# A change to a kernel

A Trainium2 kernel in raw Bass. Each change is traced through the code before it is run; then its result is given, and at the end why.

## The inputs

The reference program's inputs, by name, type and shape:

~~~text
L0_attn_a_x: float32 [16, 512, 256]
L0_attn_a_Wq: float32 [256, 256]
L0_attn_a_bq: float32 [256]
L0_attn_a_Wk: float32 [256, 256]
L0_attn_a_bk: float32 [256]
L0_attn_a_Wv: float32 [256, 256]
L0_attn_a_bv: float32 [256]
L0_attn_a_phase_bias: float32 [256]
L0_attn_b_hormone_vectors: float32 [2, 64]
L0_attn_b_norm_w: float32 [256]
L0_attn_b_in_proj_w: float32 [256, 1024]
L0_attn_b_conv_w: float32 [512, 4]
L0_attn_b_conv_b: float32 [512]
L0_attn_b_x_proj_w: float32 [512, 96]
L0_attn_b_dt_proj_w: float32 [64, 512]
L0_attn_b_dt_proj_b: float32 [512]
L0_attn_b_A_log: float32 [512, 16]
L0_attn_b_D: float32 [512]
L0_attn_b_out_proj_w: float32 [512, 256]
L0_ffn_expert_weights: float32 [2048, 2]
L0_ffn_expert_indices: int32 [2048, 2]
L0_ffn_w1_A: float32 [512, 256]
L0_ffn_w1_B: float32 [512, 1024]
L0_ffn_w2_A: float32 [512, 1024]
L0_ffn_w2_B: float32 [512, 256]
~~~

## The kernel

This version passes the check below. Parts that the changes do not touch are left out, as marked.

~~~python
import concourse.bass as bass
from concourse import mybir
from contextlib import ExitStack
import math
import numpy as np
F32 = mybir.dt.float32
I32 = mybir.dt.int32
F32R = mybir.dt.float32r
ALU = mybir.AluOpType
ACT = mybir.ActivationFunctionType
P = 128
EPS = 1e-5
class Step:
    def __init__(self, base, j, items):
        self.base, self.j, self.items = base, j, items
    def has(self, o):
        return not isinstance(self.base, int) or 0 <= 2 * self.base + self.j + o < self.items
    def reuses(self, o):
        return not isinstance(self.base, int) or 2 * self.base + self.j + o >= 2
    def item(self, o):
        return 2 * self.base + (self.j + o)
    def half(self, o):
# ... lines 23 to 25 left out
def run_steps(eng, emit, items, ahead, after=0):
# ... lines 27 to 34 left out
def attention(nc, x, wqkT, wvT, bqk, bv, phase, inv_wl, ident, x1):
    NB, S, D = x.shape
# ... lines 37 to 42 left out
    with ExitStack() as ctx:
        def sb(name, shape, dt=F32):
            return ctx.enter_context(nc.sbuf_tensor("a_" + name, shape, dt))
# ... lines 46 to 110 left out
        def rows(t, b):
            return t[bass.ds(b, 1), :, :].rearrange("a (t p) d -> p (a t) d", p=P)
        block = ctx.enter_context(nc.Block())
        @block.sync
        def _(sp):
# ... lines 116 to 122 left out
            def emit(st):
                if st.has(3):
                    h, n = st.half(3), st.turn(3)
# ... lines 126 to 128 left out
                if st.has(0):
                    h, n = st.half(0), st.turn(0)
# ... lines 131 to 140 left out
        def _(pool):
            nc.gpsimd.memset(neg_half[:, :], -0.5).then_inc(consts_set, 1)
            pool.wait_ge(consts_set, 1)
            def emit(st):
                if st.has(3):
                    h = st.half(3)
# ... lines 147 to 149 left out
                if st.has(1):
                    h, b = st.half(1), st.item(1)
                    pool.wait_ge(trig_high, 2 * b + 1)
                    nc.gpsimd.tensor_tensor(trig_lo[h][:, 0:NF, :], trig[:, 0:NF, :],
                                            trig_hi[h][:, 0:NF, :].bitcast(F32), ALU.subtract).then_inc(sin_low, 1)
            run_steps(pool, emit, NB, 3)
        @block.vector
        def _(dve):
# ... lines 158 to 163 left out
            nc.vector.tensor_tensor(w_lo[:, :, :], w_raw, w_hi[:, :, :].bitcast(F32),
                                    ALU.subtract).then_inc(w_split, 1)
# ... lines 166 to 168 left out
            def emit(st):
                if st.has(0):
                    h, b = st.half(0), st.item(0)
                    dve.wait_ge(trig_high, 2 * b + 2)
                    nc.vector.tensor_tensor(trig_lo[h][:, NF:2 * NF, :], trig[:, NF:2 * NF, :],
                                            trig_hi[h][:, NF:2 * NF, :].bitcast(F32),
                                            ALU.subtract).then_inc(cos_low, 1)
                if st.has(1):
                    h, n, b = st.half(1), st.turn(1), st.item(1)
# ... lines 178 to 190 left out
                    nc.vector.tensor_scalar(turns[:, :, :], turns[:, :, :], MAGIC, None,
                                            ALU.subtract).then_inc(reduced, 1)
# ... lines 193 to 204 left out
                if st.has(2):
                    h, n = st.half(2), st.turn(2)
# ... lines 207 to 212 left out
                    for k in range(KT):
                        dve.wait_ge(xT_high, KT * b + k + 1)
                        nc.vector.tensor_tensor(xT_lo[h][:, k, :], ps_t[k][:, :], xT_hi[h][:, k, :].bitcast(F32),
                                                ALU.subtract).then_inc(xT_copied, 1)
                if st.has(3):
                    h, n, b = st.half(3), st.turn(3), st.item(3)
# ... lines 219 to 228 left out
                if st.has(0):
                    h, n, b = st.half(0), st.turn(0), st.item(0)
# ... lines 231 to 242 left out
                if st.has(3):
                    h, n, b = st.half(3), st.turn(3), st.item(3)
# ... lines 245 to 247 left out
                    for t in range(TT):
                        ins = nc.vector.tensor_scalar(xn[h][:, t, :], xin[h][:, t, :], mv[h][:, t, 0:1],
                                                      rstd[h][:, t:t + 1], ALU.subtract, ALU.mult)
# ... lines 251 to 253 left out
        def _(act):
            act.wait_ge(shift_set, 5)
            def emit(st):
# ... lines 257 to 265 left out
                if st.has(0):
                    h, n, b = st.half(0), st.turn(0), st.item(0)
# ... lines 268 to 273 left out
                if st.has(1):
                    h, n, b = st.half(1), st.turn(1), st.item(1)
# ... lines 276 to 286 left out
                    nc.scalar.activation(trig_hi[h][:, 0:NF, :], trig[:, 0:NF, :], ACT.Copy)\
                        .then_inc(trig_high, 1)
                    act.wait_ge(trig_in_used, 3 * b + 3)
                    nc.scalar.activation(trig_hi[h][:, NF:2 * NF, :], trig[:, NF:2 * NF, :], ACT.Copy)\
# ... lines 291 to 293 left out
        def _(pe):
# ... lines 295 to 300 left out
            def emit(st):
                if st.has(1):
                    h, b = st.half(1), st.item(1)
# ... lines 304 to 306 left out
                    for f in range(NF):
                        r = take(st, f)
                        for i, (wp, xp, k) in enumerate(parts):
# ... lines 310 to 312 left out
                    for v in range(2):
                        r = take(st, NF + v)
                        for u in range(2):
                            t = 2 * v + u
                            for i, (wp, xp, k) in enumerate(parts):
# ... lines 318 to 321 left out
                if st.has(0):
                    h, n, b = st.half(0), st.turn(0), st.item(0)
# ... lines 324 to 328 left out
                    for t in range(TT):
                        if t >= 2:
                            pe.wait_ge(probs_ready, TT * b + t - 1)
                        for i, (keys, queries, f) in enumerate(steps):
# ... lines 333 to 335 left out
                if st.has(2):
                    h, b = st.half(2), st.item(2)
# ... lines 338 to 345 left out
                if st.has(0):
                    h, b = st.half(0), st.item(0)
# ... lines 348 to 359 left out
ROUTE = {}
def expert_ffn(nc, tag, x, weights, indices, experts, w1aT, w1b, w2aT, w2b, ident):
    D = x.shape[2]
    TOK, TOPK = weights.shape
    ER, FF = w1b.shape
    E = experts.shape[1]
    R = ER // E
    TS = 256
    HS = TS // P
    NT, KT, FT = TOK // P, D // P, FF // P
    NC = TOPK * NT
# ... lines 371 to 376 stand in the diff
    xf = x.rearrange("b s d -> (b s) d")
    first = "slots" not in ROUTE
    if first:
        ROUTE["slots"] = nc.dram_tensor("r_slots", [P, NH], I32, kind="Internal").ap()
        ROUTE["places"] = nc.dram_tensor("r_places", [P, NC], I32, kind="Internal").ap()
        ROUTE["owner"] = nc.dram_tensor("r_owner", [1, MT], I32, kind="Internal").ap()
    held = []
    y_rows = nc.dram_tensor(tag + "y_rows", [MT * TS, D], F32, kind="Internal").ap()
    with ExitStack() as ctx:
        def sb(name, shape, dt=F32):
            return ctx.enter_context(nc.sbuf_tensor(tag + name, shape, dt))
        def sem(name):
            held.append(nc.alloc_semaphore(tag + name))
            return held[-1]
        def psum(name, shape):
            return ctx.enter_context(nc.psum_tensor(tag + name, shape, F32))
        id_sb = sb("ident", [P, P])
        g_w = sb("g_w", [P, NT, TOPK])
        slots = sb("slots", [P, NH], I32)
# ... lines 396 to 402 stand in the diff
        ps_up = [psum(f"ps_up{q}", [P, QF, TS]) for q in range(2)]
        ps_t = psum("ps_t", [P, KT, TS])
        ps_a = psum("ps_a", [P, 2, TS])
        ps_c = psum("ps_c", [P, 2, TS])
        ps_y = psum("ps_y", [P, HS, D])
        r_loaded = sem("r_loaded")
        w_loaded = sem("w_loaded")
        up_loaded = sem("up_loaded")
        down_loaded = sem("down_loaded")
        s_ranked, s_high, s_split, s_downed = sem("s_ranked"), sem("s_high"), sem("s_split"), sem("s_downed")
        x_loaded = sem("x_loaded")
# ... lines 414 to 418 left out
        a_full, a_high, a_ready = sem("a_full"), sem("a_high"), sem("a_ready")
        up_done, gelu_done, down_done = sem("up_done"), sem("gelu_done"), sem("down_done")
        c_ready = sem("c_ready")
        y_full, y_ready = sem("y_full"), sem("y_ready")
        y_stored = [sem(f"y_stored{r}") for r in range(2)]
        y_got = [sem(f"y_got{g}") for g in range(NT // YG)]
        weighed, added = sem("weighed"), sem("added")
        stored = sem("stored")
        def load_weights(sp):
            for k in range(KT):
                for half in range(2):
# ... lines 430 to 437 stand in the diff
                    .then_inc(down_loaded, 16)
        if first:
            with ExitStack() as one:
                r_step, r_pairs, r_list, r_stored = (sem(n) for n in ("r_step", "r_pairs", "r_list", "r_stored"))
                def rt(name, shape, dt=F32):
                    return one.enter_context(nc.sbuf_tensor(tag + "r_" + name, shape, dt))
                ex_sb = rt("experts", [P, E])
                g_i = rt("g_i", [P, NT, TOPK], I32)
                g_f = rt("g_f", [P, NT, TOPK])
                hit = rt("hit", [P, TOPK, NT, E])
                ones = rt("ones", [P, P])
                zero_first = rt("zero_first", [P, E, NC])
                run = rt("run", [P, P])
                before_p = rt("before_p", [P, P])
                count = rt("count", [P, E, NC])
                upto = rt("upto", [P, E, NC])
                tiles = rt("tiles", [P, E])
                ends = rt("ends", [P, E])
                base = rt("base", [P, E])
                place_e = rt("place_e", [P, NC, E])
# ... lines 458 to 463 left out
                passed = rt("passed", [P, MT, E])
# ... lines 465 to 478 left out
                def _(dve):
# ... lines 480 to 488 left out
                    nc.vector.tensor_tensor(before_p[:, :], run[:, :], id_sb[:, :], ALU.subtract).then_inc(r_step, 1)
                    for k in range(TOPK):
                        nc.vector.tensor_tensor(hit[:, k, :, :], ex_sb[:, :].unsqueeze(1).to_broadcast([P, NT, E]),
                                                g_f[:, :, k:k + 1].to_broadcast([P, NT, E]),
# ... lines 493 to 497 left out
                    nc.vector.tensor_copy(count[:, :, :], ps_c[:, 0, 0:NC * E].rearrange("p (c e) -> p e c", e=E))\
# ... lines 499 to 505 left out
                    nc.vector.tensor_scalar(tiles[:, :], upto[:, :, NC - 1], 1.0 / TS, 0.5 - 0.5 / TS,
# ... lines 507 to 510 left out
                    nc.vector.tensor_scalar(tiles[:, :], tiles[:, :], MAGIC, None, ALU.subtract).then_inc(r_step, 1)
                    dve.wait_ge(r_step, 14)
                    nc.vector.tensor_tensor_scan(ends[:, :], ones[:, 0:E], tiles[:, :], 0.0, ALU.mult,
                                                 ALU.add).then_inc(r_step, 1)
                    nc.vector.tensor_tensor(upto[:, :, :], upto[:, :, :], count[:, :, :], ALU.subtract)\
                        .then_inc(r_step, 1)
                    dve.wait_ge(r_step, 16)
                    nc.vector.tensor_tensor(base[:, :], ends[:, :], tiles[:, :], ALU.subtract).then_inc(r_step, 1)
                    nc.vector.tensor_tensor(place_e[:, :, :], upto[:, :, :].rearrange("p e c -> p c e"),
                                            ps_a[:, 0, 0:NC * E].rearrange("p (c e) -> p c e", e=E),
                                            ALU.add).then_inc(r_step, 1)
                    dve.wait_ge(r_step, 17)
                    nc.vector.tensor_scalar(base[:, :], base[:, :], float(TS), None, ALU.mult).then_inc(r_step, 1)
                    dve.wait_ge(r_step, 19)
                    nc.vector.tensor_tensor(place_e[:, :, :], place_e[:, :, :],
                                            base[:, :].unsqueeze(1).to_broadcast([P, NC, E]),
# ... lines 527 to 532 left out
                    nc.vector.tensor_reduce(place[:, :], place_e[:, :, :], AXIS.X, ALU.add).then_inc(r_step, 1)
# ... lines 534 to 544 left out
                    nc.vector.tensor_scalar(row_hi[:, :], row_hi[:, :], MAGIC, None, ALU.subtract).then_inc(r_step, 1)
# ... lines 546 to 555 left out
                    for k in range(TOPK):
                        part = is_hi[:, k * NT:(k + 1) * NT, :]
                        nc.vector.tensor_tensor(part, part, token[:, :].unsqueeze(2).to_broadcast([P, NT, NH]),
                                                ALU.mult).then_inc(r_step, 1)
                    nc.vector.tensor_tensor(passed[:, :, :], ends[:, :].unsqueeze(1).to_broadcast([P, MT, E]),
                                            run[:, 0:MT].unsqueeze(2).to_broadcast([P, MT, E]),
                                            ALU.is_le).then_inc(r_step, 1)
                    dve.wait_ge(r_step, 32)
                    nc.vector.tensor_reduce(owner_f[:, :], passed[:, :, :], AXIS.X, ALU.add).then_inc(r_step, 1)
                    dve.wait_ge(r_step, 33)
                    nc.vector.tensor_scalar(owner[:, :], owner_f[0:1, :], float(E - 1), None,
# ... lines 567 to 570 left out
                def _(pe):
                    pe.wait_ge(r_step, 8)
                    pairs = hit[:, :, :, :].rearrange("p k t e -> p (k t e)")
                    nc.tensor.matmul(ps_a[:, 0, 0:NC * E], before_p[:, :], pairs, start=True,
                                     stop=True).then_inc(r_pairs, 1)
                    nc.tensor.matmul(ps_c[:, 0, 0:NC * E], ones[:, :], pairs, start=True,
                                     stop=True).then_inc(r_pairs, 1)
                    nc.tensor.matmul(ps_t[:, 0, 0:1], before_p[:, :], ones[:, 0:1], start=True,
                                     stop=True).then_inc(r_pairs, 1)
                    pe.wait_ge(r_step, 32)
                    for c in range(NC):
                        ins = nc.tensor.matmul(ps_y[:, 0, 0:NH], is_lo[:, c, :], is_hi[:, c, :], start=(c == 0),
                                               stop=(c == NC - 1))
                    ins.then_inc(r_pairs, 1)
# ... lines 585 to 592 stand in the diff
        stats = sb("stats", [P, HS, 6])
        mv = [sb(f"mv{r}", [P, HS, 2]) for r in range(2)]
# ... lines 595 to 601 stand in the diff
        block = ctx.enter_context(nc.Block())
        @block.sync
        def _(sp):
            if not first:
                sp.dma_start(slots[:, :], ROUTE["slots"]).then_inc(r_loaded, 16)
                sp.dma_start(places[:, :], ROUTE["places"]).then_inc(r_loaded, 16)
                sp.dma_start(owner[:, :], ROUTE["owner"]).then_inc(r_loaded, 16)
                sp.dma_start(id_sb[:, :], ident).then_inc(r_loaded, 16)
            if not first:
                load_weights(sp)
            sp.dma_start(g_w[:, :, :], weights.rearrange("(t p) k -> p t k", p=P)).then_inc(x_loaded, 16)
            sp.dma_start(x_all[:, :, :], xf[0:TOK, :].rearrange("(t p) d -> p t d", p=P)).then_inc(x_loaded, 16)
            for j in range(MT):
                sp.wait_ge(y_ready, j + 1)
                sp.dma_start(y_rows[j * TS:(j + 1) * TS, :].rearrange("(h p) d -> p h d", p=P),
# ... lines 617 to 622 left out
        def _(pool):
            def fetch(j):
                if j >= XR:
                    pool.wait_ge(xn_ready, j - XR + 1)
                for h in range(HS):
                    n = HS * j + h
                    nc.gpsimd.indirect_dma_start(xg[j % XR][:, h, :], None, xf,
                                                 bass.IndirectOffsetOnAxis(slots[:, n:n + 1], 0))\
# ... lines 631 to 637 left out
            def stage(j):
                e = pool.value_load(owner[0:1, j:j + 1], min_val=0, max_val=E - 1)
                if j >= 2:
                    pool.wait_ge(a_full, j - 1)
                nc.gpsimd.tensor_copy(s_1a[j % 2][:, :, :],
                                      w_1a[:, :, bass.ds(e, 1), :, :].rearrange("p k a h r -> p k (a h r)"))\
# ... lines 644 to 646 left out
                nc.gpsimd.tensor_copy(s_2a[j % 2][:, :, :], w_2a[:, :, bass.ds(e * R, R)]).then_inc(s_downed, 1)
# ... lines 648 to 666 left out
            for t in range(NT):
                for k in range(TOPK):
                    c = k * NT + t
                    nc.gpsimd.indirect_dma_start(y_back[:, c, :], None, y_rows,
                                                 bass.IndirectOffsetOnAxis(places[:, c:c + 1], 0))\
                        .then_inc(y_got[t // YG], 16)
        @block.vector
        def _(dve):
# ... lines 675 to 688 left out
            def normalise(j):
                r = j % 2
                dve.wait_ge(rstd_done, j + 1)
                if j >= 2:
                    dve.wait_ge(xT_full, j - 1)
                for h in range(HS):
                    ins = nc.vector.tensor_scalar(xn[r][:, h, :], xg[j % XR][:, h, :], mv[r][:, h, 0:1],
                                                  rstd[r][:, h:h + 1], ALU.subtract, ALU.mult)
                ins.then_inc(xn_ready, 1)
            def turned(j):
                dve.wait_ge(xT_full, j + 1)
                if j >= 2:
                    dve.wait_ge(a_full, j - 1)
# ... lines 702 to 710 stand in the diff
                    dve.wait_ge(y_full, j - 1)
                nc.vector.tensor_copy(c_sb[j % 2][:, :], ps_c[:, j % 2, :]).then_inc(c_ready, 1)
            def split(j):
                e = dve.value_load(owner[0:1, j:j + 1], min_val=0, max_val=E - 1)
# ... lines 715 to 721 stand in the diff
            measure(0)
            measure(1)
            normalise(0)
            normalise(1)
            measure(2)
            turned(0)
            split(0)
            low(0)
            for j in range(MT + 1):
                if j + 1 < MT:
                    turned(j + 1)
# ... lines 733 to 742 left out
            for t in range(NT):
                dve.wait_ge(y_got[t // YG], 16 * TOPK * YG)
                for k in range(TOPK):
                    if k:
                        dve.wait_ge(weighed, t + 1)
                    nc.vector.scalar_tensor_tensor(out=x_all[:, t, :], in0=y_back[:, k * NT + t, :],
                                                   scalar=g_w[:, t, k:k + 1], in1=x_all[:, t, :], op0=ALU.mult,
                                                   op1=ALU.add).then_inc(added if k else weighed, 1)
        @block.scalar
        def _(act):
            def high(j):
# ... lines 754 to 760 stand in the diff
                    act.wait_ge(down_done, 2 * j + q - 1)
                nc.scalar.activation(hid[q][:, :, :], ps_up[q][:, :, :], ACT.Gelu).then_inc(gelu_done, 1)
            def y_out(j):
                act.wait_ge(y_full, j + 1)
                if j >= 2:
                    act.wait_ge(y_stored[j % 2], 16 * (j // 2))
                nc.scalar.activation(y_sb[j % 2][:, :, :], ps_y[:, :, :], ACT.Copy).then_inc(y_ready, 1)
            def split(j):
# ... lines 769 to 779 stand in the diff
                if j < MT:
                    bend(j, 0)
                if j + 1 < MT:
                    split(j + 1)
                if j < MT:
                    bend(j, 1)
                if j + 1 < MT:
                    high(j + 1)
                if j:
                    y_out(j - 1)
        @block.tensor
        def _(pe):
# ... lines 792 to 802 left out
            def ranks(j):
                pe.wait_ge(s_ranked, j + 1)
                pe.wait_ge(xT_ready, j + 1)
                if j >= 2:
                    pe.wait_ge(a_ready, j - 1)
                for k in range(KT):
                    ins = nc.tensor.matmul(ps_a[:, j % 2, :],
                                           s_1a[j % 2][:, k, :],
                                           xT[j % 2][:, k, :], start=(k == 0), stop=(k == KT - 1))
                ins.then_inc(a_full, 1)
            def up(j, q):
                if q == 0:
                    pe.wait_ge(s_split, j + 1)
# ... lines 816 to 827 stand in the diff
                if q == 0:
                    pe.wait_ge(s_downed, j + 1)
                    if j >= 2:
                        pe.wait_ge(c_ready, j - 1)
                for f in range(QF):
                    n = QF * q + f
                    side = n % 2
                    ins = nc.tensor.matmul(ps_c[side * R:(side + 1) * R, j % 2, :],
                                           s_2a[j % 2][:, n, :], hid[q][:, f, :],
                                           start=(n < 2), stop=(n >= FT - 2), skip_group_check=True)
                ins.then_inc(down_done, 1)
            def back(j):
                e = pe.value_load(owner[0:1, j:j + 1], min_val=0, max_val=E - 1)
# ... lines 841 to 843 left out
                for h in range(HS):
                    ins = nc.tensor.matmul(ps_y[:, h, :], c_sb[j % 2][:, h * P:(h + 1) * P],
                                           w_2b[:, bass.ds(e, 1), :].rearrange("p a d -> p (a d)"),
# ... lines 847 to 867 left out
def mamba(nc, x_in, out, w_in, conv_w, conv_b, norm_w, w_x, w_dt, b_dt, a_log, d_skip, w_out,
          pick_bc, sum_n, ident):
    NB, S, D = x_in.shape
    DI = w_out.shape[0]
    K = conv_w.shape[2]
    R = w_dt.shape[0]
    RX = w_x.shape[1]
    N = (RX - R) // 2
    TT, KT, CT = S // P, D // P, DI // P
    CH, Q = 32, P // 32
    G = N // Q
    NP = N // 2
    UN = CT * NP
    PAD = K - 1
    RING = 4
# ... lines 883 to 911 stand in the diff
    order = [turn for i in sorted(TURNS) for turn in TURNS[i]]
    BANK = {(kind, k): n % 2 for n, (kind, k, _) in enumerate(order)}
    BEFORE = {(kind, k): [order[m] if m >= 0 else (*order[m][:2], order[m][2] - 1)
                          for m in range(n - 2, n - len(order), -2)]
              for n, (kind, k, _) in enumerate(order)}
    assert len(order) % 2 == 0
    with ExitStack() as ctx:
        def sb(name, shape, dt=F32):
            return ctx.enter_context(nc.sbuf_tensor("m_" + name, shape, dt))
        def sem(name):
            return ctx.enter_context(nc.semaphore("m_" + name))
# ... lines 923 to 958 left out
        u_sb = [sb(f"u{h}", [P, CT, S]) for h in range(2)]
# ... lines 960 to 975 left out
        a_ready = sem("a_ready")
# ... lines 977 to 987 left out
        v_full, u_ready = sem("v_full"), sem("u_ready")
# ... lines 989 to 1012 left out
        OVER = {"T": (hT_ready, KT), "U": (up_ready, CT), "V": (u_ready, CT), "Z": (z_ready, CT),
                "X": (xd_ready, 1), "B": (bt_ready, 1), "DT": (dt_part, CT), "DU": (duT_ready, CT),
                "Y": (gated, CT), "O": (o_added, 2)}
        def rows(t, b):
            return t[bass.ds(b, 1), :, :].rearrange("a (t p) d -> p (a t) d", p=P)
# ... lines 1018 to 1025 left out
        def _(sp):
# ... lines 1027 to 1030 left out
            for dst, src in ((cb[:, :], conv_b), (wx[:, :, :], w_x.rearrange("(k p) e -> p k e", p=P)),
                             (wdt[0:R, :], w_dt)):
# ... lines 1033 to 1049 left out
            def emit(st):
# ... lines 1051 to 1061 left out
                if st.has(1):
                    b = st.item(1)
                    sp.wait_ge(xd_ready, b + 1)
                    for q in range(Q):
                        sp.dma_start(c_rows[G * q:G * q + G, :], xd[bass.ds(R + N + q, G, step=Q), :])\
# ... lines 1067 to 1086 left out
        def _(pool):
            pool.wait_ge(consts_set, 3)
            def norm(st):
# ... lines 1090 to 1099 left out
                nc.gpsimd.tensor_tensor(res_scale[:, :], rstd[:, :], minus[:, :], ALU.subtract).then_inc(norm_ready, 1)
# ... lines 1101 to 1111 left out
            def finish_dt(st, o, k):
                h, b = st.half(o), st.item(o)
                n = CT * b + k
                pool.wait_ge(sp_log, n + 1)
                pool.wait_ge(sp_back, n + 1)
                nc.gpsimd.tensor_tensor(sp_l[:, :], sp_l[:, :], sp_a[:, :], ALU.subtract).then_inc(sp_fix, 1)
                pool.wait_ge(sp_fix, n + 1)
                pool.wait_ge(dt_part, n + 1)
                nc.gpsimd.tensor_tensor(dt_sb[:, k, :], dt_sb[:, k, :], sp_l[:, :], ALU.add).then_inc(dt_ready, 1)
                pool.wait_ge(dt_ready, n + 1)
                if k >= 2 or st.has(o - 1):
                    pool.wait_ge(du_full, n - 1)
                nc.gpsimd.tensor_tensor(du_sb[:, k % 2, :], dt_sb[:, k, :], u_sb[h][:, k, :],
                                        ALU.mult).then_inc(du_ready, 1)
            def emit(st):
                for i in range(UN):
                    if st.has(0):
                        b, n = st.item(0), i % NP
                        pool.wait_ge(scanned, UN * b + i + 1)
                        if i < NP:
# ... lines 1132 to 1141 stand in the diff
        @block.vector
        def _(dve):
            nc.vector.memset(neg_half[:, :], -0.5).then_inc(consts_set, 1)
            nc.vector.memset(minus[:, :], -1.0).then_inc(consts_set, 1)
            nc.vector.memset(eps[:, :], EPS).then_inc(consts_set, 1)
            nc.vector.memset(wdt[R:RX, :], 0.0).then_inc(set_up, 1)
            nc.vector.memset(xd[RX:RX + 1, :], 1.0).then_inc(set_up, 1)
            nc.vector.memset(up[:, :, 0:PAD], 0.0).then_inc(set_up, 1)
            nc.vector.memset(decay[:, :, :, 0:1], 0.0).then_inc(set_up, 1)
            dve.wait_ge(w_loaded, 16 * 4)
            for c in range(CT):
                for k in range(K):
# ... lines 1154 to 1157 left out
            dve.wait_ge(a_ready, 1)
            nc.vector.tensor_scalar(aneg[:, :, :], aneg[:, :, :], -1.0, None, ALU.mult).then_inc(a_neg, 1)
            def dt_relu(st, o, k):
                b = st.item(o)
                n = CT * b + k
                dve.wait_ge(sp_exp, n + 1)
                if st.has(o - 1):
                    dve.wait_ge(decay_ready, UN * b - UN + NP * (k + 1))
                nc.vector.scalar_tensor_tensor(out=dt_sb[:, k, :], in0=f_bank("DT", k)[:, :], scalar=0.0,
                                               in1=sp_e[:, :], op0=ALU.max, op1=ALU.add).then_inc(dt_part, 1)
# ... lines 1168 to 1173 left out
            def gate(st, o, c):
                h, b = st.half(o), st.item(o)
                n = CT * b + c
                f = f_bank("Y", c)
                dve.wait_ge(y_full, n + 1)
                nc.vector.scalar_tensor_tensor(out=f[:, :], in0=u_sb[h][:, c, :], scalar=dsk[:, c:c + 1],
# ... lines 1180 to 1183 left out
            def scale(st, o, i):
                h, b = st.half(o), st.item(o)
# ... lines 1186 to 1195 left out
            def diagonal(st, o, n):
                h, b = st.half(o), st.item(o)
# ... lines 1198 to 1203 left out
            def emit(st):
                for i in range(UN):
# ... lines 1206 to 1212 left out
                        nc.vector.tensor_tensor_scan(state[:, r, :, :].rearrange("p n t -> p (n t)"),
                                                     decay[:, r, :, :].rearrange("p n t -> p (n t)"),
                                                     ps_d[i % 2][:, :, :].rearrange("p n t -> p (n t)"), 0.0,
                                                     ALU.mult, ALU.add).then_inc(scanned, 1)
                    if i % 2 and i + 3 < UN and st.has(0):
                        scale(st, 0, i + 3)
                    if i % 2 and i + 3 >= UN and st.has(1):
                        scale(st, 1, i + 3 - UN)
                    if i == 1 and st.has(-1):
                        y_read(st, -1, 3)
                    if i in (9, 17, 25) and st.has(0):
# ... lines 1224 to 1235 stand in the diff
                                                f_bank("O", v)[:, :].rearrange("p (t d) -> p t d", d=D),
                                                ALU.add).then_inc(o_added, 1)
                    if i in (12, 20, 28) and st.has(0):
                        gate(st, 0, (i - 12) // 8)
                    if i == 14 and st.has(2):
                        b = st.item(2)
                        dve.wait_ge(xin_loaded, 16 * (b + 1))
                        if st.has(1):
                            dve.wait_ge(norm_ready, 4 * b)
                        for t in range(TT):
                            nc.vector.bn_stats(stats[:, t, :], xin[:, t, :])
                        dve.drain()
# ... lines 1248 to 1255 stand in the diff
                    if i in (26, 28, 30) and st.has(1):
                        diagonal(st, 1, i - 25)
            run_steps(dve, emit, NB, 2, 1)
        @block.scalar
        def _(act):
            act.wait_ge(w_loaded, 16 * 4)
            act.wait_ge(v_loaded, 16 * 4)
            act.wait_ge(a_loaded, 16 * Q * CT)
            nc.scalar.preload_act_table_set("exp_and_others")
            nc.scalar.activation(aneg[:, :, :], aneg[:, :, :], ACT.Exp).then_inc(a_ready, 1)
            act.wait_ge(a_neg, 1)
# ... lines 1267 to 1279 left out
            def softplus(st, o, k):
                b = st.item(o)
                n = CT * b + k
                f = f_bank("DT", k)
                act.wait_ge(dt_full, n + 1)
                if k or st.has(o - 1):
                    act.wait_ge(dt_ready, n)
                nc.scalar.activation(sp_a[:, :], f[:, :], ACT.Abs).then_inc(sp_abs, 1)
                act.wait_ge(sp_abs, n + 1)
                nc.scalar.activation(sp_e[:, :], sp_a[:, :], ACT.Exp, scale=-1.0).then_inc(sp_exp, 1)
                act.wait_ge(sp_exp, n + 1)
                nc.scalar.activation(sp_a[:, :], sp_e[:, :], ACT.Identity, bias=1.0).then_inc(sp_sum, 1)
                act.wait_ge(sp_sum, n + 1)
                nc.scalar.activation(sp_l[:, :], sp_a[:, :], ACT.Ln).then_inc(sp_log, 1)
                nc.scalar.preload_act_table_set("exp_and_others")
                nc.scalar.activation(sp_a[:, :], sp_a[:, :], ACT.Identity, bias=-1.0).then_inc(sp_back, 1)
            def to_duT(st, o, c):
                b = st.item(o)
                act.wait_ge(du_full, CT * b + c + 1)
                if st.has(o - 1):
                    act.wait_ge(drive_full, UN * b - UN + NP * (c + 1))
                nc.scalar.activation(duT[:, c, :, :].rearrange("p t d -> p (t d)"), f_bank("DU", c)[:, :],
                                     ACT.Copy).then_inc(duT_ready, 1)
            def silu(st, dst, kind, full, done, pair):
                h, b = st.half(1), st.item(1)
                for c in pair:
                    act.wait_ge(full, CT * b + c + 1)
                    if st.reuses(1) and kind == "V":
                        act.wait_ge(gated, CT * (b - 2) + c + 1)
                    if st.reuses(1) and kind == "Z" and c == pair[0]:
                        act.wait_ge(o_full, 2 * (b - 1))
                    bias = cb[:, c:c + 1] if kind == "V" else 0.0
                    nc.scalar.activation(dst[h][:, c, :], f_bank(kind, c)[:, :], ACT.Silu,
                                         bias=bias).then_inc(done, 1)
                nc.scalar.preload_act_table_set("exp_and_others")
            def emit(st):
                for i in range(UN):
                    if i < UN - 2 and st.has(0):
                        decays(st, 0, i + 2)
                    if i >= UN - 2 and st.has(1):
                        decays(st, 1, i + 2 - UN)
                    if i == 0 and st.has(1):
                        h, b = st.half(1), st.item(1)
                        for k in range(KT):
                            act.wait_ge(t_full, KT * b + k + 1)
                            if k == 0 and st.has(0):
# ... lines 1326 to 1335 stand in the diff
                        elif st.has(0):
# ... lines 1337 to 1349 stand in the diff
                            act.wait_ge(c_stored, 16 * Q * b)
# ... lines 1351 to 1357 stand in the diff
                            act.wait_ge(b_ready, NP // 2 * (b - 1))
                            act.wait_ge(scaled, UN // 2 * (b - 1))
                        f = f_bank("B", 0)[:, 0:TT * RX].rearrange("p (t r) -> p r t", r=RX)[:, R:R + N, :]
# ... lines 1361 to 1371 stand in the diff
                            act.wait_ge(stored, 16 * (b - 2))
                        if st.has(1):
                            act.wait_ge(res_stored, 16 * b)
                        for t in range(TT):
                            ins = nc.scalar.activation(xw[:, t, :], xin[:, t, :], ACT.Identity,
                                                       scale=res_scale[:, t:t + 1], bias=res_shift[:, t:t + 1])
                        ins.then_inc(res_made, 1)
                    if i == 28 and st.has(2):
                        for t in range(TT):
                            nc.scalar.activation(xin[:, t, :], xin[:, t, :], ACT.Identity,
                                                 scale=h_scale[:, t:t + 1], bias=h_shift[:, t:t + 1])\
# ... lines 1383 to 1385 left out
        def _(pe):
# ... lines 1387 to 1404 left out
            def turn(st, kind, k, o):
                if not st.has(o):
                    return
                h, b = st.half(o), st.item(o)
                if kind == "U":
                    project_in(st, o, "U", k, k, u_full)
# ... lines 1411 to 1418 left out
                if kind == "V":
# ... lines 1420 to 1424 left out
                    ins.then_inc(v_full, 1)
                if kind == "X":
                    f = take(st, kind, k)
                    pe.wait_ge(u_ready, CT * (b + 1))
                    for c in range(CT):
                        ins = nc.tensor.matmul(f[0:RX, :], wx[:, c, :], u_sb[h][:, c, :],
                                               start=(c == 0), stop=(c == CT - 1))
                    ins.then_inc(x_full, 1)
                if kind == "B":
# ... lines 1434 to 1439 left out
                if kind == "DT":
# ... lines 1441 to 1444 left out
                if kind == "DU":
# ... lines 1446 to 1451 left out
                if kind == "Y":
# ... lines 1453 to 1457 left out
                if kind == "O":
# ... lines 1459 to 1515 left out
def kernel(**inputs):
# ... lines 1517 to 1519 left out
    NB, S, D = x.shape
# ... lines 1521 to 1526 left out
    R, CH, E = m["dt_proj_w"].shape[0], 32, 8
    Q = P // CH
    G = N // Q
    part = np.arange(P)
    state_row = R + Q * np.arange(2 * G)[:, None] + (part % Q)[None, :]
    pick_bc = np.arange(R + 2 * N)[:, None, None] == state_row[None, :, :]
    sum_n = (part // Q)[:, None] == np.arange(CH)[None, :]
    lay = {
# ... lines 1535 to 1542 left out
        "experts": np.tile(np.arange(E, dtype=np.float32), (P, 1)),
# ... lines 1544 to 1546 left out
        "w1b": f["w1_B"],
# ... lines 1548 to 1569 left out
    ffn_args = [ap[n] for n in ("weights", "indices", "experts", "w1aT", "w1b", "w2aT", "w2b", "ident")]
# ... lines 1571 to 1578 left out
~~~

## The check

Each version is built for the chip and then run in the instruction-level simulator with its race detector on. The run must end, and the outputs must be finite and agree with the reference within bounds. A version can fail by a data race, a semaphore race, a deadlock, NaN or inf, wrong values, a read of memory that it has not written, or a refusal by the build. The simulator fills memory that was never written with NaN and refuses most reads of bytes that still belong to an earlier tile. The race detector takes semaphore waits and drains, with what follows from them, as order. Queue order serves between TensorE's matmuls and transposes, except in the row-tile case below; on another engine it does not order a compute instruction's write after an earlier compute instruction's read, whatever the distance. It also counts as data races, when nothing orders them, two engines on one PSUM bank and 32-partition quadrant, reads included; two matmuls from different row tiles of one tiling mode into one bank and quadrant; and two Pool instructions in which different Q7 cores both read or both write the same 16 partitions, the cores being counted from each operand's start partition. A wait on an engine's compute instruction covers its earlier compute instructions. Most reads of SBUF or PSUM bytes last written under another tensor's name are refused, padding included.

## Change 1, to the kernel above

~~~diff
--- before.py
+++ after.py
@@ -371,6 +371,7 @@
     MT = (TOK * TOPK + E * (TS - 1)) // TS
     NH = MT * HS
     QF = FT // 2
+    HF = FF // 2
     MAGIC = 1.5 * 2.0 ** 23
     XR = 4
     YG = 4
@@ -396,7 +397,7 @@
         places = sb("places", [P, NC], I32)
         owner = sb("owner", [1, MT], I32)
         w_1a = sb("w_1a", [P, KT, E, 2, R])
-        w_1b = sb("w_1b", [P, E, FF])
+        w_1b = sb("w_1b", [P, E, 2, HF // 2])
         w_2a = sb("w_2a", [P, FT, ER])
         w_2b = sb("w_2b", [P, E, D])
         neg_half = sb("neg_half", [P, HS])
@@ -430,8 +431,10 @@
                     sp.dma_start(w_1a[:, k, :, half, :],
                                  w1aT[k * P:(k + 1) * P, :].rearrange("p (e r) -> p e r", r=R)).then_inc(w_loaded, 16)
             for half in range(2):
-                sp.dma_start(w_1b[half * R:(half + 1) * R, :, :], w1b.rearrange("(e r) f -> r e f", r=R))\
-                    .then_inc(up_loaded, 16)
+                for q in range(2):
+                    cols = slice(HF * q + HF // 2 * half, HF * q + HF // 2 * (half + 1))
+                    sp.dma_start(w_1b[half * R:(half + 1) * R, :, q, :], w1b[:, cols].rearrange("(e r) f -> r e f", r=R))\
+                        .then_inc(up_loaded, 16)
             sp.dma_start(w_2a[:, :, :], w2aT.rearrange("(q p) e -> p q e", p=P)).then_inc(down_loaded, 16)
             for half in range(2):
                 sp.dma_start(w_2b[half * R:(half + 1) * R, :, :], w2b.rearrange("(e r) d -> r e d", r=R))\
@@ -585,8 +588,8 @@
         x_all = sb("x_all", [P, NT, D])
         y_back = sb("y_back", [P, NC, D])
         s_1a = [sb(f"s_1a{r}", [P, KT, 2 * R]) for r in range(2)]
-        s_hi = [sb(f"s_hi{r}", [P, FF], F32R) for r in range(2)]
-        s_lo = [sb(f"s_lo{r}", [P, FF], F32R) for r in range(2)]
+        s_hi = [sb(f"s_hi{r}", [P, HF], F32R) for r in range(2)]
+        s_lo = [sb(f"s_lo{r}", [P, HF], F32R) for r in range(2)]
         s_2a = [sb(f"s_2a{r}", [P, FT, R]) for r in range(2)]
         xg = [sb(f"xg{r}", [P, HS, D]) for r in range(XR)]
         xn = [sb(f"xn{r}", [P, HS, D]) for r in range(2)]
@@ -595,7 +598,7 @@
         var_eps = [sb(f"var_eps{r}", [P, HS]) for r in range(2)]
         rstd = [sb(f"rstd{r}", [P, HS]) for r in range(2)]
         xT = [sb(f"xT{r}", [P, KT, TS]) for r in range(2)]
-        a_split = [sb(f"a_split{r}", [P, TS], F32R) for r in range(2)]
+        a_split = [sb(f"a_split{r}", [P, 2, TS], F32R) for r in range(2)]
         hid = [sb(f"hid{q}", [P, QF, TS]) for q in range(2)]
         c_sb = [sb(f"c_sb{r}", [P, TS]) for r in range(2)]
         y_sb = [sb(f"y_sb{r}", [P, HS, D]) for r in range(2)]
@@ -702,9 +705,8 @@
                 nc.vector.tensor_copy(xT[j % 2][:, :, :], ps_t[:, :, :]).then_inc(xT_ready, 1)
             def low(j):
                 dve.wait_ge(a_high, j + 1)
-                half = a_split[j % 2][R:P, :]
-                nc.vector.tensor_tensor(half, ps_a[R:P, j % 2, :], half.bitcast(F32), ALU.subtract)\
-                    .then_inc(a_ready, 1)
+                nc.vector.tensor_tensor(a_split[j % 2][:, 1, :], ps_a[:, j % 2, :],
+                                        a_split[j % 2][:, 0, :].bitcast(F32), ALU.subtract).then_inc(a_ready, 1)
             def ranks_out(j):
                 dve.wait_ge(down_done, 2 * j + 2)
                 if j >= 2:
@@ -715,7 +717,7 @@
                 dve.wait_ge(s_high, j + 1)
                 if j >= 2:
                     dve.wait_ge(up_done, 2 * j - 2)
-                nc.vector.tensor_tensor(s_lo[j % 2][:, :], w_1b[:, bass.ds(e, 1), :].rearrange("p a f -> p (a f)"),
+                nc.vector.tensor_tensor(s_lo[j % 2][:, :], w_1b[:, bass.ds(e, 1), :, :].rearrange("p a q f -> p (a q f)"),
                                         s_hi[j % 2][:, :].bitcast(F32), ALU.subtract).then_inc(s_split, 1)
             if not first:
                 dve.wait_ge(r_loaded, 64)
@@ -754,7 +756,7 @@
                 act.wait_ge(a_full, j + 1)
                 if j >= 2:
                     act.wait_ge(up_done, 2 * j - 2)
-                nc.scalar.activation(a_split[j % 2][:, :], ps_a[:, j % 2, :], ACT.Copy).then_inc(a_high, 1)
+                nc.scalar.activation(a_split[j % 2][:, 0, :], ps_a[:, j % 2, :], ACT.Copy).then_inc(a_high, 1)
             def bend(j, q):
                 act.wait_ge(up_done, 2 * j + q + 1)
                 if j:
@@ -769,11 +771,11 @@
                 e = act.value_load(owner[0:1, j:j + 1], min_val=0, max_val=E - 1)
                 if j >= 2:
                     act.wait_ge(up_done, 2 * j - 2)
-                nc.scalar.activation(s_hi[j % 2][:, :], w_1b[:, bass.ds(e, 1), :].rearrange("p a f -> p (a f)"),
+                nc.scalar.activation(s_hi[j % 2][:, :], w_1b[:, bass.ds(e, 1), :, :].rearrange("p a q f -> p (a q f)"),
                                      ACT.Copy).then_inc(s_high, 1)
             if not first:
                 act.wait_ge(r_loaded, 64)
-            act.wait_ge(up_loaded, 32)
+            act.wait_ge(up_loaded, 64)
             split(0)
             high(0)
             for j in range(MT + 1):
@@ -816,12 +818,13 @@
                     pe.wait_ge(a_ready, j + 1)
                 if j:
                     pe.wait_ge(gelu_done, 2 * j + q - 1)
-                for f in range(QF):
-                    cols = slice((QF * q + f) * P, (QF * q + f + 1) * P)
-                    nc.tensor.matmul(ps_up[q][:, f, :], s_hi[j % 2][:, cols], a_split[j % 2][:, :],
-                                     start=True, stop=False)
-                    ins = nc.tensor.matmul(ps_up[q][:, f, :], s_lo[j % 2][:, cols], a_split[j % 2][:, :],
-                                           start=False, stop=True)
+                for f in range(2):
+                    cols = slice((2 * q + f) * P, (2 * q + f + 1) * P)
+                    for n, (part, x_part) in enumerate(((s_hi, 0), (s_hi, 1), (s_lo, 0))):
+                        for half in range(2):
+                            side = slice(half * R, (half + 1) * R)
+                            ins = nc.tensor.matmul(ps_up[q][:, 2 * half + f, :], part[j % 2][side, cols],
+                                                   a_split[j % 2][side, x_part, :], start=(n == 0), stop=(n == 2))
                 ins.then_inc(up_done, 1)
             def down(j, q):
                 pe.wait_ge(gelu_done, 2 * j + q + 1)
@@ -883,29 +886,28 @@
     SR = 2
     TURNS = {
         0: [("T", 0, 1), ("T", 1, 1)],
-        1: [("DT", 3, 0), ("U", 0, 1)],
-        2: [("U", 1, 1)],
-        3: [("Y", 3, -1), ("V", 0, 1)],
-        4: [("V", 1, 1)],
-        5: [("U", 2, 1)],
-        6: [("U", 3, 1), ("DU", 3, 0)],
-        7: [("V", 2, 1)],
-        8: [("V", 3, 1)],
-        10: [("X", 0, 1)],
-        11: [("Y", 0, 0)],
-        12: [("B", 0, 1)],
-        13: [("DT", 0, 1)],
-        15: [("O", 0, -1)],
-        17: [("DT", 1, 1)],
-        18: [("DU", 0, 1)],
-        19: [("Y", 1, 0)],
-        20: [("O", 1, -1)],
-        22: [("DT", 2, 1)],
-        23: [("DU", 1, 1)],
+        2: [("DU", 1, 0), ("U", 0, 1)],
+        3: [("Y", 3, -1), ("U", 1, 1)],
+        5: [("V", 0, 1)],
+        6: [("V", 1, 1)],
+        7: [("DT", 2, 0)],
+        9: [("U", 2, 1)],
+        10: [("U", 3, 1)],
+        11: [("Y", 0, 0), ("DU", 2, 0)],
+        13: [("V", 2, 1)],
+        14: [("V", 3, 1)],
+        15: [("DT", 3, 0)],
+        16: [("O", 0, -1)],
+        18: [("X", 0, 1)],
+        19: [("Y", 1, 0), ("DU", 3, 0)],
+        20: [("B", 0, 1)],
+        21: [("DT", 0, 1)],
+        22: [("O", 1, -1)],
         24: [("Z", 0, 1)],
         25: [("Z", 1, 1)],
+        26: [("DU", 0, 1)],
         27: [("Y", 2, 0)],
-        28: [("DU", 2, 1)],
+        28: [("DT", 1, 1)],
         29: [("Z", 2, 1)],
         30: [("Z", 3, 1)],
     }
@@ -1132,10 +1134,10 @@
                             pool.wait_ge(c_loaded[n], 16 * (b + 1))
                         s = state[:, i % RING, :, :]
                         nc.gpsimd.tensor_tensor(s, s, c_all[:, n, :, :], ALU.mult).then_inc(weighed, 1)
-                    if i == 3 and st.has(0):
-                        finish_dt(st, 0, 3)
-                    if i in (15, 19, 24) and st.has(1):
-                        finish_dt(st, 1, (15, 19, 24).index(i))
+                    if i in (9, 17) and st.has(0):
+                        finish_dt(st, 0, i // 8 + 1)
+                    if i in (23, 30) and st.has(1):
+                        finish_dt(st, 1, (23, 30).index(i))
                     if i == 15 and st.has(2):
                         norm(st)
             run_steps(pool, emit, NB, 2, 1)
@@ -1224,12 +1226,12 @@
                         y_read(st, 0, (i - 9) // 8)
                     if i == 0 and st.has(0):
                         diagonal(st, 0, NP - 1)
-                    if i == 2 and st.has(0):
-                        dt_relu(st, 0, 3)
+                    if i in (9, 17) and st.has(0):
+                        dt_relu(st, 0, i // 8 + 1)
                     if i == 4 and st.has(-1):
                         gate(st, -1, 3)
-                    if i in (16, 21) and st.has(-1):
-                        b, v = st.item(-1), (i - 16) // 5
+                    if i in (17, 23) and st.has(-1):
+                        b, v = st.item(-1), (i - 17) // 6
                         dve.wait_ge(res_back, 16 * (b + 1))
                         dve.wait_ge(o_full, 2 * b + v + 1)
                         nc.vector.tensor_tensor(xw[:, 2 * v:2 * v + 2, :], xw[:, 2 * v:2 * v + 2, :],
@@ -1248,8 +1250,8 @@
                         for t in range(TT):
                             ins = nc.vector.bn_aggr(mv[:, t, :], stats[:, t, :])
                         ins.then_inc(mv_done, 1)
-                    if i in (15, 19, 24) and st.has(1):
-                        dt_relu(st, 1, (15, 19, 24).index(i))
+                    if i in (23, 30) and st.has(1):
+                        dt_relu(st, 1, (23, 30).index(i))
                     if i == 25 and st.has(1):
                         dve.wait_ge(bt_ready, st.item(1) + 1)
                         nc.vector.tensor_copy(ps_bt[st.half(1)], bt[st.half(1)][:, :, :]).then_inc(bt_put, 1)
@@ -1326,10 +1328,10 @@
                                 act.wait_ge(z_full, CT * b)
                             nc.scalar.activation(hT[:, k, :], f_bank("T", k)[:, :], ACT.Copy,
                                                  scale=nw[:, k:k + 1]).then_inc(hT_ready, 1)
-                    if i == 1 and st.has(0):
-                        softplus(st, 0, 3)
-                    if i in (1, 2, 5, 6) and st.has(1):
-                        b, c = st.item(1), (1, 2, 5, 6).index(i)
+                    if i in (8, 16) and st.has(0):
+                        softplus(st, 0, i // 8 + 1)
+                    if i in (2, 3, 9, 10) and st.has(1):
+                        b, c = st.item(1), (2, 3, 9, 10).index(i)
                         act.wait_ge(u_full, CT * b + c + 1)
                         if c >= 2:
                             act.wait_ge(v_full, CT * b + c - 1)
@@ -1337,13 +1339,13 @@
                             act.wait_ge(v_full, CT * (b - 1) + c + 3)
                         nc.scalar.activation(up[:, c % 2, PAD:PAD + S], f_bank("U", c)[:, :],
                                              ACT.Copy).then_inc(up_ready, 1)
-                    if i in (4, 8) and st.has(1):
-                        silu(st, u_sb, "V", v_full, u_ready, (0, 1) if i == 4 else (2, 3))
+                    if i in (6, 14) and st.has(1):
+                        silu(st, u_sb, "V", v_full, u_ready, (0, 1) if i == 6 else (2, 3))
                     if i in (25, 30) and st.has(1):
                         silu(st, z_sb, "Z", z_full, z_ready, (0, 1) if i == 25 else (2, 3))
-                    if i == 6 and st.has(0):
-                        to_duT(st, 0, 3)
-                    if i == 11 and st.has(1):
+                    if i in (3, 12, 20) and st.has(0):
+                        to_duT(st, 0, 1 + (3, 12, 20).index(i))
+                    if i == 19 and st.has(1):
                         b = st.item(1)
                         act.wait_ge(x_full, b + 1)
                         if st.has(0):
@@ -1351,7 +1353,7 @@
                             act.wait_ge(weighed, UN * b - UN + NP)
                             act.wait_ge(dt_full, CT * b)
                         nc.scalar.activation(xd[0:RX, :], f_bank("X", 0)[0:RX, :], ACT.Copy).then_inc(xd_ready, 1)
-                    if i == 12 and st.has(1):
+                    if i == 21 and st.has(1):
                         b = st.item(1)
                         act.wait_ge(b_full, b + 1)
                         if st.reuses(1):
@@ -1361,11 +1363,11 @@
                         f = f.rearrange("p (g q) t -> p q g t", q=Q)
                         nc.scalar.activation(bt[st.half(1)][:, :, :].rearrange("p (q g) t -> p q g t", q=Q), f,
                                              ACT.Copy).then_inc(bt_ready, 1)
-                    if i in (14, 18, 23) and st.has(1):
-                        softplus(st, 1, (14, 18, 23).index(i))
-                    if i in (19, 24, 29) and st.has(1):
-                        to_duT(st, 1, (i - 19) // 5)
-                    if i == 26 and st.has(2):
+                    if i in (22, 29) and st.has(1):
+                        softplus(st, 1, (22, 29).index(i))
+                    if i == 27 and st.has(1):
+                        to_duT(st, 1, 0)
+                    if i == 25 and st.has(2):
                         b = st.item(2)
                         act.wait_ge(norm_ready, 4 * (b + 1))
                         if st.has(-1):
~~~

### Trace

1. The hunks, in order.
- FFN constants: `HF = FF // 2` is new. `w_1b` becomes [P, E, 2, HF//2].
- FFN loads: four DMAs on `up_loaded` instead of two.
- FFN tiles: `s_hi`/`s_lo` become [P, HF]; `a_split` becomes [P, 2, TS].
- FFN vector: `low` reads all of `ps_a` and writes slot 1; `split` uses the new view.
- FFN scalar: `high` writes slot 0; `split` uses the new view; the wait becomes `up_loaded` 64.
- FFN tensor: `up` uses 64-row operands and writes `ps_up[q][:, 2*half+f, :]`.
- Mamba `TURNS`: a new order, hence new `BANK` and `BEFORE`.
- Mamba Pool: `finish_dt` moves to i = 9, 17 (o=0) and 23, 30 (o=1).
- Mamba Vector: `dt_relu` moves likewise; the O additions move to 17 and 23.
- Mamba Scalar: softplus at 8, 16, 22, 29; U copies at 2, 3, 9, 10; V silu at 6, 14; `to_duT` at 3, 12, 20 (o=0) and 27 (o=1); X at 19, B at 21; the residual at 25.

2. FFN columns. The hard-coded `range(2)` fits FT=8, FF=1024, QF=4, HF=512. Partition half h and index q hold columns 512q+256h to 512q+256h+255. In `up`, `cols` starts at (2q+f)*128 in the flattened (q f) axis, so the chunk is 4q+2h+f. The output index is 2h+f inside `ps_up[q]`, also chunk 4q+2h+f, which matches `n = QF*q + f` in `down`. Source and destination of each load are both [R, E, 256]. Values hold.

3. FFN arithmetic. The groups add hi·hi, hi·lo and lo·hi. The lo·lo term is dropped, a second-order residue. Both halves of `ps_a` carry the ranks, because `s_1a` has 2R columns, so slots 0 and 1 are valid in both partition halves.

4. Do the row tiles of `up` meet in a bank? Each chunk is 256 fp32, 1 KiB. Half 0 writes chunks 0 and 1, the first 2 KiB bank; half 1 writes chunks 2 and 3, the second. `f=0` finishes with `n == 2` before `f=1` starts, so the Trainium skill's PSUM page rule, that a start clears bits over a whole bank, costs nothing. The tiles stay in separate banks.

5. Reuse of `a_split`. `high(j)` waits `up_done` 2j-2, which is both halves of `up(j-2)`, and those followed `a_ready` j-1, hence `low(j-2)`. `low(j)` waits `a_high` j+1, behind the same point. Widening the Vector read of `ps_a` to quadrants 0 and 1 adds no pair of instructions: the tensor writes and scalar reads already covered all partitions, and the old Vector read met them in quadrants 2 and 3. Four loads give 64, the new wait, and Vector `split` sits behind `s_high`. This closes on printed lines.

6. Mamba order by index, with the turn's i and its consumer:
- 0 T0@0 and 1 T1@0, Scalar 0
- 2 DU1@2, Scalar `to_duT` 3
- 3 U0@2, Scalar 2
- 4 Y3@3, Vector `gate` 4
- 5 U1@3, Scalar 3
- 6 V0@5 and 7 V1@6, Scalar 6
- 8 DT2@7, Vector 9
- 9 U2@9, 10 U3@10
- 11 Y0@11, 12 DU2@11
- and so on to 29 Z3@30.

There are 30 turns, so the even assertion holds. `BANK` alternates, so each turn needs the consumer of the turn two places earlier.

7. Do dt and du arrive in time? Units 8 to 15 use k=1. `finish_dt` k=1 is at 30 of the previous step, DU1 at 2, `to_duT` 1 at 3, and `decays` for unit 8 at Scalar i=6. For k=2: softplus 8, `dt_relu` 9, DU2 11, `to_duT` 12, decays at 14. For k=3: 16, 17, 19, 20, decays at 22. For k=0: 22, 23, 26, 27, decays at 30. The `du_full` n-1 wait at Pool i=9 asks for DU0, from 26 of the previous step; at 30 it asks for DU3, from 19. Each comes earlier.

8. Late bank releases. DU3@19 needs X copied by Scalar at 19, with X made at 18. Z3@30 needs DT1 through Vector at 30, whose softplus is at Scalar 29. None of these consumers sits behind a later turn at the same i. Also late is Y3@3, released by DU1's consumer at Scalar i=3.

9. Y3@3 followed by hand for a middle step, item b at o=0, with b-1 and b+1 present. The list for ("Y", 3) starts at `order[4-2]`, which is ("DU", 1, 0). `OVER["DU"]` is `(duT_ready, CT)`, so Y3 needs `duT_ready` at 4b+2. That increment comes from `to_duT(st, 0, 1)`, at Scalar i=3.

Scalar's body at i=3, after `decays`, meets `if i in (2, 3, 9, 10) and st.has(1)`. With c=1 it runs `act.wait_ge(u_full, CT * b + c + 1)`, where b is the next item. This asks for U1 of that item. Only afterwards, past the silu branches, comes `if i in (3, 12, 20) and st.has(0)` with `to_duT`.

On the tensor engine, U1 is the second entry of `3: [("Y", 3, -1), ("U", 1, 1)]`, behind Y3. So Y3 waits for `duT_ready`, `to_duT` stands behind Scalar's wait for U1, and U1 stands behind Y3.

10. Can something break that ring? The body of `take` and the Y branch are left out, but `gate` reads `f_bank("Y", c)`, so Y3 does write that bank, and `BEFORE` names DU1 first. A missing wait there would be a bank race instead. Earlier increments cannot serve: `duT_ready` before this `to_duT` is 4b+1, from DU0 at i=27 of the previous step. In the old order DU3 was consumed at Scalar i=6, after the U3 copy, while U3 preceded DU3 on the tensor queue, so no ring stood there. The ring needs three consecutive items. The input list gives `L0_attn_a_x` 16 items of 512, and the step code also has a non-integer base where `has` is always true.

11. Weighing. The FFN hunks close; their riskiest access, two row tiles in `ps_up`, is closed by index `2 * half + f`. The mamba ring of step 9 does not depend on timing: all three engines issue in fixed order, so it stops every schedule as soon as a step has items at -1, 0 and 1. The forecast is a hang at turn Y3 of the mamba stage.

Verdict before the run: it deadlocks (chance of passing: 10 in 100).

### Result

The version deadlocked.

~~~text
DeadlockException: Deadlock detected!
simulate(): machine quiescent with 6 timeline(s) still parked — deadlock:
  Core 0: PE waits for ACT, ACT waits for PE.
  The program has branches, so an instruction said to be still to come may never run.
  Core 0: PE is stuck at I-12152 (EventSemaphore, just before kernel.py:1458): m_duT_ready (Sem166) is 5 and must be >= 6. ACT I-10033 (Activation, kernel.py:1303) would add 1, but comes 3 instructions after I-10029, where ACT is stuck; 18 more instructions would add to it.
  Core 0: ACT is stuck at I-10029 (EventSemaphore, just before kernel.py:1340): m_u_full (Sem152) is 9 and must be >= 10. PE I-12160 (Matmult, kernel.py:1404) would add 1, but comes 7 instructions after I-12152, where PE is stuck; 14 more instructions would add to it.
  Core 0: DVE is stuck at I-8322 (TensorScalarPtr, kernel.py:1181): m_y_full (Sem167) is 3 and must be >= 4. PE I-12156 (Matmult, kernel.py:1458) would add 1, but comes 4 instructions after I-12152, where PE is stuck; 20 more instructions would add to it.
  Core 0: SP is stuck at I-6808 (DMACopy, kernel.py:1068): m_xd_ready (Sem159) is 2 and must be >= 3. ACT I-10133 (Activation, kernel.py:1355) would add 1, but comes 74 instructions after I-10029, where ACT is stuck; 3 more instructions would add to it.
  Core 0: PL is stuck at I-7225 (EventSemaphore, just before kernel.py:1136): m_scanned (Sem193) is 37 and must be >= 38. DVE I-8329 (TensorScalarPtr, kernel.py:1215) would add 1, but comes 4 instructions after I-8322, where DVE is stuck; 154 more instructions would add to it.
~~~

## Trying a fix

Step 9 found this ring. PE waits at Y3 for `m_duT_ready` 6 (4·1+2), with 5 there; ACT waits for `m_u_full` 10 (4·2+1+1), with 9. Repair: release DU1's bank before ACT waits for U1, so at i=2, since DU1 precedes U0 on PE.

~~~diff
--- before.py
+++ after.py
@@ -1344,6 +1344,6 @@
                     if i in (25, 30) and st.has(1):
                         silu(st, z_sb, "Z", z_full, z_ready, (0, 1) if i == 25 else (2, 3))
-                    if i in (3, 12, 20) and st.has(0):
-                        to_duT(st, 0, 1 + (3, 12, 20).index(i))
+                    if i in (2, 12, 20) and st.has(0):
+                        to_duT(st, 0, 1 + (2, 12, 20).index(i))
                     if i == 19 and st.has(1):
                         b = st.item(1)
~~~

At i=2 Scalar first waits for U0, which PE issues after DU1, so `du_full` adds no new dependency in a middle step; the `drive_full` count belongs to the previous item. Y3 then finds its bank released before U1 is awaited. The other turns keep earlier or same-index consumers without a visible ring. Left-out SP order around the later X copy and output store, and the new FFN arithmetic, remain the risks, so passing is likely but not certain. Chance of passing: 77 in 100.

The patched version passed the check.

The run confirms that no ring is left at Y3 and showed no second fault in the simulator; the patched version was not run on a chip. The patch cures the fault: no wait is dropped, and only `to_duT` for k=1 moves, one index earlier. The change is otherwise kept whole. The SP order that the forecast named rests on left-out lines. The FFN hunks passed with the rest, but no run tested them alone.

## Why change 1 failed

The deciding rule comes from the code and the message: each engine meets its own waits in written order, so a release written behind a wait cannot serve what that wait needs. Before the change, U1 preceded Y3 on the tensor queue, and the turn before Y3 in its bank was U0, whose copy Scalar writes ahead of its wait for U1. The ring has no timing in it, so a chip would hang too (not run); the Trainium skill's page on debugging hangs names unsatisfiable semaphore waits as a usual cause.

The trace in hindsight. Step 9 decided it, and the message bears out its order of waits. Steps 9 and 10 rested on the left-out `take` and Y branch; the PE wait on `m_duT_ready` just before the Y matmul settles that. Step 10's item count came from the input list; the stuck run shows that items 0 to 2 exist. Step 11 counts three engines, but the ring holds two, PE and ACT; the message shows DVE only stuck behind it, at its wait for Y3. FF=1024 in step 2 is what the input list gives: `L0_ffn_w1_B` is [512, 1024]. The trace named no second fault, and none showed. The failing run does not itself prove the FFN hunks; the patched version keeps them unchanged and passes, which supports steps 2 to 5 in the simulator.

To carry over. When turns that share PSUM banks are reordered, take each bank's previous turn and find its consumer's exact place within the other engine's loop body; a wait that stands earlier in that engine's order, at the same index or an earlier one, may need a turn queued behind the one that wants the bank.
